# A change to a kernel

A Trainium2 kernel in raw Bass. Each change is traced through the code before it is run; then its result is given, and at the end why.

## The inputs

The reference program's inputs, by name, type and shape:

~~~text
L0_attn_x: float32 [8, 512, 128]
L0_attn_w_qkv: float32 [128, 384]
L0_attn_w_out: float32 [128, 128]
L0_attn_b_out: float32 [128]
L0_ffn_w_gate: float32 [352, 128]
L0_ffn_w_up: float32 [352, 128]
L0_ffn_w_down: float32 [128, 352]
L1_attn_Wq: float32 [128, 128]
L1_attn_bq: float32 [128]
L1_attn_Wk: float32 [128, 128]
L1_attn_bk: float32 [128]
L1_attn_Wv: float32 [128, 128]
L1_attn_bv: float32 [128]
L1_attn_Wo: float32 [128, 128]
L1_attn_bo: float32 [128]
L1_ffn_Wr1: float32 [128, 32]
L1_ffn_br1: float32 [32]
L1_ffn_Wr2: float32 [32, 8]
L1_ffn_br2: float32 [8]
L1_ffn_Ws1: float32 [128, 512]
L1_ffn_bs1: float32 [512]
L1_ffn_Ws2: float32 [512, 128]
L1_ffn_bs2: float32 [128]
L1_ffn_We1: float32 [8, 128, 512]
L1_ffn_be1: float32 [8, 512]
L1_ffn_We2: float32 [8, 512, 128]
L1_ffn_be2: float32 [8, 128]
~~~

## The kernel

This version passes the check below. Parts that the changes do not touch are left out, as marked.

~~~python
import concourse.bass as bass
from concourse import mybir
from concourse.alu_op_type import AluOpType as ALU
from contextlib import ExitStack
FP32 = mybir.dt.float32
BF16 = mybir.dt.bfloat16
I32 = mybir.dt.int32
U32 = mybir.dt.uint32
ACT = mybir.ActivationFunctionType
AX = mybir.AxisListType
P = 128
B, T = 8, 512
NT = T // P
NH, HD = 16, 8
NP = 3
NQK = NP * NP - 1
HALF = NQK * HD
VW = HD + 1
HG = 4
NG = NH // HG
NB = NG // 2
F0 = 352
FC = [(0, 128), (128, 128), (256, 96)]
QB = 16
NE, FE = 9, 512
EC = FE // P
EPS = 1e-5
SCALE = 1.0 / float(HD) ** 0.5
NRING, NACC, NMX = 2, 2, 2
NEX = 3
NPAIR = NH * NT // 2
SLOTS = NG * NT
LEAD = 3
XT_SLOT, QK_SLOT, HT_SLOT = 6, 8, 12
# ... lines 35 to 39 left out
TWO_ONES = 1.0 + 127 * 2.0 ** -16
def head(g, j):
    return (g // 2 * HG + j) * 2 + g % 2
def main_rows(u):
    return slice(u * HALF, u * HALF + HALF)
def rest_rows(u):
    return slice(HALF - HD, HALF) if u else slice(HALF, HALF + HD)
def max_row(u, a):
    return HALF - HD - 2 + a if u else HALF + HD + a
def score_rows(u):
    return slice(0, P) if u else slice(0, HALF + HD + 2)
class Ring:
    def __init__(self, banks, ahead, turn, last):
        self.banks = banks
        self.uses = {"ahead": ahead, "turn": turn, "last": last}
        self.index = {part: {name: n for n, name in enumerate(names)} for part, names in self.uses.items()}
    def count(self, part, bank, until=None):
        n = len(self.uses[part]) if until is None else until
        return len(range(bank, n, self.banks))
    def at(self, part, it, name):
        n = self.index[part][name]
        bank = n % self.banks
        before = self.count(part, bank, n)
        if part != "ahead":
            before = it * self.count("turn", bank) + (self.count("ahead", bank) + before)
        return bank, before
    def start(self, part, it, bank):
        return 0 if part == "ahead" else it * self.count("turn", bank) + self.count("ahead", bank)
def maxima_of_chunk(e, c):
    r = []
    for layer, by_expert, before in ((0, M0_BY_EXPERT, M0_IN_PROJECTION), (1, M1_BY_EXPERT, 0)):
        n, first = by_expert[e], before + sum(by_expert[:e])
        r += [(layer, first + i) for i in range(n * c // EC, n * (c + 1) // EC)]
    return r
def maxima_of_slot(k):
    first = 2 * (M0_IN_PROJECTION + sum(M0_BY_EXPERT))
    left, slots = 2 * NPAIR - first, M0_SLOT - 1
    n = [] if k == 0 or k >= M0_SLOT else range(first + left * (k - 1) // slots, first + left * k // slots)
    return [(i // (2 * NT) * 2 + i % 2, i // 2 % NT) for i in n]
def ring_uses():
    def ffn_up(t):
        return [("gate", t), ("up", t)]
    def attention_out(l, after_sums=(), after_oT=(), after_aT=()):
        return [*after_sums, *[("oT", l, t) for t in range(0, NT, 2)], *after_oT, ("aT", l), *after_aT, ("out", l)]
    def turn(last):
        r = [] if last else ["xT0", "q0", "k0"]
        r += ["hT0", "hT1", "hT2", "down"]
        if last:
            r += attention_out(0) + ["xT1"]
        else:
            r += attention_out(0, ["xqT", "v0"], ffn_up(0), ffn_up(1)) + ffn_up(2) + ffn_up(3) + ["xT1"]
        r += ["v1", "q1", "k1", "r1", ("H", 0, 0), "lg"]
        for e in range(NE):
            if e == 3:
                r += ["wT"]
            for c in range(EC):
                if (e, c) == M1_CHUNK:
                    r += ["m1"]
                if (e, c) != (0, 0):
                    r += [("H", e, c)]
        for k in range(SLOTS):
            if k == M0_SLOT and not last:
                r += ["m0"]
            r += [] if last else [("T", *tile) for tile in maxima_of_slot(k)]
        return r + attention_out(1)
    def lead():
        return [("E", 0, k, i) for k in range(LEAD) for i in range(HG // 2)]
    def pairs(last):
        r = [("E", 0, k, i) for k in range(LEAD, SLOTS) for i in range(HG // 2)]
        r += [] if last else [("M", 0, pair) for pair in range(M0_IN_PROJECTION)]
        for e in range(NE):
            for c in range(EC):
                r += [("M", *m) for m in maxima_of_chunk(e, c) if m[0] == 1 or not last]
        r += [("E", 1, k, i) for k in range(SLOTS) for i in range(HG // 2)]
        return r if last else r + lead()
    ahead = ["xT0", "q0", "k0", "v0", "wg", "wu", "wd", "xqT"]
    for t in range(NT):
# ... lines 117 to 119 left out
    for e in range(NE):
        acc += (["mb"] if e == 3 else []) + ([("o", e - 1)] if e else [])
    acc += [("o", NE - 1)] + [("pv", 1, n) for n in range(NB)]
    return (Ring(NRING, ahead, turn(False), turn(True)), Ring(NACC, [], acc, acc),
            Ring(NMX, [("M", 0, pair) for pair in range(NPAIR)] + lead(), pairs(False), pairs(True)))
def two_layers(nc, x, w_qkv, w_out0, b_out0, w_gate, w_up, w_down, wqT, wkT, wvT, woT, bq, bk, bv, bo,
# ... lines 126 to 128 left out
    with ctx:
        def sb(name, shape, dt=FP32):
            return ctx.enter_context(nc.sbuf_tensor(name, shape, dt))
        def sem(name):
            return ctx.enter_context(nc.semaphore(name))
# ... lines 134 to 156 left out
        qk_f = sb("qk_f", [P, 2, T])
# ... lines 158 to 175 left out
        NQ = T // QB
# ... lines 177 to 180 left out
        gsum, gpair, e2, tg = sb("gsum", [P, NT]), sb("gpair", [P, NT, 2]), sb("e2", [P, NT]), sb("tg", [P, NT, 2])
        wa, wb = sb("wa", [P, NT, 8]), sb("wb", [P, NT, 8])
        w9 = sb("w9", [P, NT, NE])
        w9T = r1_sb[0:NE, :]
        rb = [ctx.enter_context(nc.psum_tensor(f"ring{i}", [P, 512], FP32)) for i in range(NRING)]
        acc = [ctx.enter_context(nc.psum_tensor(f"sums{i}", [P, 512], FP32)) for i in range(NACC)]
        mx = [ctx.enter_context(nc.psum_tensor(f"mx{i}", [P, 2, 512], FP32)) for i in range(NMX)]
        ring_full = [sem(f"ring_full{i}") for i in range(NRING)]
        ring_free = [sem(f"ring_free{i}") for i in range(NRING)]
        acc_free = [sem(f"acc_free{i}") for i in range(NACC)]
        mx_full = [sem(f"mx_full{i}") for i in range(NMX)]
        mx_free = [sem(f"mx_free{i}") for i in range(NMX)]
        weights_in, fp4_in = sem("weights_in"), sem("fp4_in")
        qkv0_in = sem("qkv0_in")
        consts_set, vec_set = sem("consts_set"), sem("vec_set")
        fp4_done, ones_set = sem("fp4_done"), sem("ones_set")
        x_in, x_used = sem("x_in"), sem("x_used")
        var_ready = [sem("var_ready0"), sem("var_ready1")]
        rstd_ready = [sem("rstd_ready0"), sem("rstd_ready1")]
        xn_ready = [sem("xn_ready0"), sem("xn_ready1")]
        res_ready = sem("res_ready")
        qk_split, p3_ready = sem("qk_split"), sem("p3_ready")
        scratch_out = sem("scratch_out")
        stack_in = [[sem(f"stack_in{l}_{hp}") for hp in range(NH // 2)] for l in range(2)]
        rest_in = [sem("rest_in0"), sem("rest_in1")]
        nm_row_in = [sem("nm_row_in0"), sem("nm_row_in1")]
        low_rows_in = sem("low_rows_in")
        pv_done = sem("pv_done")
        xq_ready, h_ready = sem("xq_ready"), sem("h_ready")
        lgd_ready, le_ready, gd_ready, e2_ready = sem("lgd_ready"), sem("le_ready"), sem("gd_ready"), sem("e2_ready")
        w9_ready = sem("w9_ready")
        mb_done, o_done = sem("mb_done"), sem("o_done")
        macc_free = sem("macc_free")
        N_WEIGHT_DMAS, N_FP4_DMAS, N_STORES, N_STACK, N_ROWS = 17, 7, 16 * 8, 16 * 4, 16 * 4
        def wait(eng, s, value):
            if type(value) is not int or value > 0:
                eng.wait_ge(s, value)
        def nth(l, b):
            if l == 0:
                return b * 2 if type(b) is not int or b > 0 else 1
            return b * 2 + 3 if type(b) is not int else b * 2 + 2
        def read_out(eng, part, it, name):
            bank, before = ring.at(part, it, name)
            eng.wait_ge(ring_free[bank], before + 1)
        def pair_read_out(eng, part, it, name):
            bank, before = mxs.at(part, it, name)
            eng.wait_ge(mx_free[bank], before + 1)
        def sums_read_out(eng, part, it, name):
            bank, before = accs.at(part, it, name)
            eng.wait_ge(acc_free[bank], before + 2)
        def slots_before(l, b):
            return b * (2 * SLOTS) + l * SLOTS
        def ex_buffer(l, k):
            return (2 + k + (1 - l) * SLOTS) % NEX
        block = ctx.enter_context(nc.Block())
        x_rows, out_rows = x.rearrange("b t c -> (b t) c"), out.rearrange("b t c -> (b t) c")
        @block.sync
        def _(sp):
            for dst, src in [(x_sb[:, :, :], None), (wqkv_sb[:, :], w_qkv), (wo_sb[0][:, :], w_out0), (wo_sb[1][:, :], woT),
                             (bo_sb[0][:, :], b_out0.partition_broadcast(P)),
                             (wq1_sb[:, :], wqT), (wk1_sb[:, :], wkT), (wv1_sb[:, :], wvT),
                             (bqk_sb[:, 0:1], bq.rearrange("(p a) -> p a", a=1)),
                             (bqk_sb[:, 1:2], bk.rearrange("(p a) -> p a", a=1)),
                             (bv_sb[:, :], bv.partition_broadcast(P)),
                             (wr1_sb[:, :], wr1), (br1_sb[:, :], br1.rearrange("(p a) -> p a", a=1)),
                             (wr2_sb[:, :], wr2), (br2_sb[:, :], br2.partition_broadcast(P)),
                             (b1_sb[:, :], b1), (b2_sb[:, :], b2)]:
                if src is None:
                    sp.dma_start(dst, x[0].rearrange("(t p) c -> p t c", p=P)).then_inc(x_in, 16)
                elif src is w_qkv:
                    sp.dma_start(dst, src).then_inc(qkv0_in, 16)
                else:
                    sp.dma_start(dst, src).then_inc(weights_in, 16)
            registers = []
            def fixed(value):
                if type(value) is int:
                    return value
                register = sp.alloc_register(f"fixed{len(registers)}")
                registers.append(register)
                sp.reg_mov(register, value)
                return sp.snap(register)
            def x_values(b):
                return fixed(b), fixed(b * T)
            def load_x(values):
                used, row = values
                sp.wait_ge(x_used, used)
                sp.wait_ge(xn_ready[0], used)
                sp.dma_start(x_sb[:, :, :], x_rows[bass.ds(row, T), :].rearrange("(t p) c -> p t c", p=P)).then_inc(x_in, 16)
            def stack_values(l, b):
                return fixed(nth(l, b)), fixed(nth(l, b) * N_STORES)
            def store_parts(l, values):
                split, stored = values
                sp.wait_ge(qk_split, split)
                sp.wait_ge(p3_ready, split)
                by_row = scratch[l].rearrange("m h (d n) t -> m (h d) n t", n=NQK)
                last_row = rest[l].rearrange("m h d t -> m (h d) t")
                for i in range(NP):
                    n = slice(NP * i, min(NP * i + NP, NQK))
                    width = n.stop - n.start
                    sp.dma_start(by_row[0, :, n, :], parts[:, i:i + 1, 0, :].broadcast_to([P, width, T])).then_inc(scratch_out, 16)
                    sp.dma_start(by_row[1, :, n, :], parts[:, 0:width, 1, :]).then_inc(scratch_out, 16)
                for m in range(2):
                    sp.dma_start(last_row[m], parts[:, NP - 1, m, :]).then_inc(scratch_out, 16)
                sp.wait_ge(scratch_out, stored)
            def load_stacks(l, first, last):
                for h in range(first, last):
                    for m, dst in ((1, ks[l]), (0, qs[l])):
                        sp.dma_start(dst[main_rows(h % 2), h, :], scratch[l, m, h]).then_inc(stack_in[l][h // 2], 16)
                for m, dst in ((1, ks[l]), (0, qs[l])):
                    for u in range(2):
                        heads = slice(first + u, last, 2)
                        sp.dma_start(dst[rest_rows(u), heads, :], rest[l, m, heads].rearrange("h d t -> d h t")).then_inc(rest_in[l], 16)
            def read_out_values(part, it, name):
                bank, before = ring.at(part, it, name)
                return ring_free[bank], fixed(before + 1)
            def load_max_rows(l, values):
                sp.wait_ge(*values)
                max_rows_of(l, 0, NH, nm_row_in[l])
            def max_rows_of(l, first, last, done):
                for a in range(2):
                    for u in range(2):
                        r = max_row(u, a)
                        sp.dma_start(qs[l][r:r + 1, first + u:last:2, :], nm_hl[u:last - first:2, a, :]).then_inc(done, 16)
            def turn(it, part):
                last = part == "last"
                if not last:
                    next_x, stacks0 = x_values(it + 1), stack_values(0, it + 1)
                    rows0 = read_out_values(part, it, "m0")
                    half_done, all_done = fixed(slots_before(0, it) + SLOTS // 2), fixed(slots_before(1, it))
                stacks1, rows1 = stack_values(1, it), read_out_values(part, it, "m1")
                if not last:
                    load_x(next_x)
                    store_parts(0, stacks0)
                    sp.wait_ge(pv_done, half_done)
                    load_stacks(0, 0, NH // 2)
                    sp.wait_ge(pv_done, all_done)
                    load_stacks(0, NH // 2, NH)
                store_parts(1, stacks1)
                load_stacks(1, 0, NH)
                load_max_rows(1, rows1)
                if not last:
                    load_max_rows(0, rows0)
            sp.wait_ge(ones_set, 4)
            store_parts(0, stack_values(0, 0))
            load_stacks(0, 0, NH // 2)
            load_stacks(0, NH // 2, NH)
            sp.dma_start(w1_sb[:, :, :], w1).then_inc(weights_in, 16)
            sp.dma_start(w2_sb[:, :, :, :], w2).then_inc(weights_in, 16)
            sp.wait_ge(ones_set, 8)
            for name, first, done in (("m0_low", 0, low_rows_in), ("m0_high", NH // 2, nm_row_in[0])):
                sp.wait_ge(*read_out_values("ahead", 0, name))
                max_rows_of(0, first, first + NH // 2, done)
            with sp.Fori(0, B - 1) as it:
                turn(it, "turn")
            turn(B - 1, "last")
        @block.gpsimd
        def _(pool):
            pool.memset(work[:, :], 0.0).then_inc(consts_set, 1)
            pool.memset(ident[:, :], 0.0).then_inc(consts_set, 1)
            pool.dma_start(bo_sb[1][:, :], bo.partition_broadcast(P)).then_inc(macc_free, 16)
            pool.wait_ge(consts_set, 2)
            pool.affine_select(out=ident[:, :], in_=ident[:, :], compare_op=ALU.not_equal, fill=1.0,
                               base=0, pattern=[[-1, P]], channel_multiplier=1).then_inc(consts_set, 1)
            pool.iota(iota8[:, :], pattern=[[1, 8]], base=0, channel_multiplier=0,
                      allow_small_or_imprecise_dtypes=True).then_inc(consts_set, 1)
            pool.memset(minus_half[:, :], -0.5).then_inc(consts_set, 1)
            pool.wait_ge(consts_set, 5)
            def rstd_of(l, b):
                pool.wait_ge(var_ready[l], b + 1)
                pool.tensor_tensor(rstd[:, :], veps[:, :], minus_half[:, :], ALU.pow).then_inc(rstd_ready[l], 1)
            def residual0(b):
                for t in range(NT):
                    last = pool.tensor_tensor(acc0[:, t, :], x_sb[:, t, :], bo_sb[0][:, :], ALU.add)
                last.then_inc(x_used, 1)
            def residual1(b):
                pool.wait_ge(macc_free, b * 16 + 16)
                for t in range(NT):
                    last = pool.tensor_tensor(macc[:, t, :], x1[:, t, :], bo_sb[1][:, :], ALU.add)
                last.then_inc(res_ready, 1)
            def third_part(l, b):
                pool.wait_ge(qk_split, nth(l, b))
                for m in range(2):
                    last = pool.tensor_tensor(parts[:, 2, m, :], qk_f[:, m, :], parts[:, 1, m, :], ALU.subtract)
                last.then_inc(p3_ready, 1)
            def store_out(part, it):
                read_out(pool, part, it, ("out", 1))
                pool.dma_start(out_rows[bass.ds(it * T, T), :].rearrange("(t p) c -> p t c", p=P), macc[:, :, :]).then_inc(macc_free, 16)
            def set_ones(l):
                for n, (rows, first, value) in enumerate([(qs[l][0:HALF], 1, 0.0), (ks[l][0:32], 1, 0.0),
                                                          (ks[l][32:HALF], 1, TWO_ONES), (ks[l][HALF:HALF + 32], 0, TWO_ONES)]):
                    pool.memset(rows[:, first:NH:2, :].bitcast(FP32), value).then_inc(ones_set, 1)
                    pool.wait_ge(ones_set, l * 4 + n + 1)
            rstd_of(0, 0)
            pool.wait_ge(rstd_ready[0], 1)
            set_ones(0)
            third_part(0, 0)
            pool.wait_ge(p3_ready, 1)
            set_ones(1)
            pool.wait_ge(weights_in, 16 * N_WEIGHT_DMAS)
            residual0(0)
            with pool.Fori(0, B - 1) as it:
                rstd_of(0, it + 1)
                third_part(0, it + 1)
                rstd_of(1, it)
                residual0(it + 1)
                residual1(it)
                third_part(1, it)
                store_out("turn", it)
            rstd_of(1, B - 1)
            residual1(B - 1)
            third_part(1, B - 1)
            store_out("last", B - 1)
            pool.wait_ge(macc_free, 16 * B + 16)
        @block.scalar
        def _(act):
            def from_ring(part, it, name):
                bank, before = ring.at(part, it, name)
                act.wait_ge(ring_full[bank], before + 1)
                return rb[bank], ring_free[bank]
            def copy_out(part, it, name, dst, rows=P, width=T):
                bank, free = from_ring(part, it, name)
                act.copy(dst, bank[0:rows, 0:width]).then_inc(free, 1)
            def values0(part, it):
                bank, free = from_ring(part, it, "v0")
                if part != "ahead":
                    act.wait_ge(pv_done, slots_before(1, it))
                act.copy(vs[0][:, :, :, VW:VW + HD].rearrange("p t h d -> p (t h) d"),
                         bank[:, :].rearrange("p (n d) -> p n d", d=HD)).then_inc(free, 1)
            def gates(part, it, t):
                bank, free = from_ring(part, it, ("gate", t))
                if t >= 2:
                    read_out(act, part, it, ("up", t - 2))
                act.activation(sg[:, t % 2, :], bank[:, 0:F0], ACT.Silu).then_inc(free, 1)
            def qk_out(l, part, it, b):
                wait(act, p3_ready, nth(l, b) - 1)
                for m, name in ((0, f"q{l}"), (1, f"k{l}")):
                    bank, free = from_ring(part, it, name)
                    if l == 0:
                        act.copy(qk_f[:, m, :], bank[:, :]).then_inc(free, 1)
                    else:
                        act.activation(qk_f[:, m, :], bank[:, :], ACT.Identity, bias=bqk_sb[:, m:m + 1]).then_inc(free, 1)
            def ffn_hidden(part, it, chunks):
                for c in chunks:
                    n = FC[c][1]
                    copy_out(part, it, f"hT{c}", hqT[0:n, c, :], rows=n)
            def buffer_free(l, b, k):
                if type(b) is not int or slots_before(l, b) + k >= NEX:
                    act.wait_ge(pv_done, slots_before(l, b) + (k - (NEX - 1)))
            def exponentials(l, part, it, b, k):
                if l == 1 and k == 1:
                    act.wait_ge(o_done, it * NE + NE)
                elif l == 0 or k >= NEX:
                    buffer_free(l, b, k)
                for i in range(HG // 2):
                    bank, before = mxs.at(part, it, ("E", l, k, i))
                    act.wait_ge(mx_full[bank], before + 1)
                    act.activation(ex[:, ex_buffer(l, k), 2 * i:2 * i + 2, :], mx[bank][:, :, :], ACT.Exp, scale=SCALE).then_inc(mx_free[bank], 1)
            def turn(it, part):
                last = part == "last"
                for k in range(LEAD, SLOTS):
                    if k == XT_SLOT + 1 and not last:
                        copy_out(part, it, "xT0", xnT[0][:, :])
                    if k == QK_SLOT + 1 and not last:
                        qk_out(0, part, it, it + 1)
                    if k == HT_SLOT + 1:
                        ffn_hidden(part, it, (0, 1))
                    if k == HT_SLOT + 3:
                        ffn_hidden(part, it, (2,))
                    exponentials(0, part, it, it, k)
                if last:
                    copy_out(part, it, ("aT", 0), attT[:, :])
                    copy_out(part, it, "xT1", xnT[1][:, :])
                else:
                    copy_out(part, it, "xqT", xqT[:, :])
                    values0(part, it)
                    gates(part, it, 0)
                    copy_out(part, it, ("aT", 0), attT[:, :])
                    gates(part, it, 1)
                    gates(part, it, 2)
                    gates(part, it, 3)
                    copy_out(part, it, "xT1", xnT[1][:, :])
                qk_out(1, part, it, it)
                bank, free = from_ring(part, it, "r1")
                act.activation(r1_sb[:, :], bank[0:32, :], ACT.Relu, bias=br1_sb[:, 0:1]).then_inc(free, 1)
                for e in range(NE):
                    if e == 0:
                        act.wait_ge(pv_done, slots_before(1, it))
                    if e == 3:
                        copy_out(part, it, "wT", w9T[:, :], rows=NE)
                    if e >= 2:
                        act.wait_ge(o_done, it * NE + (e - 1))
                    for c in range(EC):
                        bank, free = from_ring(part, it, ("H", e, c))
                        act.activation(ex[:, e % 2, c, :], bank[:, :], ACT.Silu, bias=b1_sb[:, e * EC + c:e * EC + c + 1]).then_inc(free, 1)
                    if e == 0:
                        act.wait_ge(lgd_ready, it + 1)
                        act.activation(le[:, :, :], le[:, :, :], ACT.Exp).then_inc(le_ready, 1)
                    if e == 1:
                        act.wait_ge(gd_ready, it + 1)
                        act.activation(e2[:, :], e2[:, :], ACT.Tanh, scale=0.25).then_inc(e2_ready, 1)
                for k in range(SLOTS):
                    exponentials(1, part, it, it, k)
                if not last:
                    exponentials(0, part, it, it + 1, 0)
                    exponentials(0, part, it, it + 1, 1)
                copy_out(part, it, ("aT", 1), attT[:, :])
                if not last:
                    exponentials(0, part, it, it + 1, 2)
            act.wait_ge(consts_set, 1)
            for a, w in ((0, w_gate), (3, w_up)):
                for c, (f, n) in enumerate(FC):
                    act.dma_start(work[0:n, (a + c) * P:(a + c + 1) * P], w[f:f + n, :]).then_inc(fp4_in, 16)
            act.dma_start(work[:, 6 * P:6 * P + F0], w_down).then_inc(fp4_in, 16)
            copy_out("ahead", 0, "xT0", xnT[0][:, :])
            qk_out(0, "ahead", 0, 0)
            values0("ahead", 0)
            for name, dst in (("wg", wgT), ("wu", wuT)):
                copy_out("ahead", 0, name, dst[:, :], width=F0)
            bank, free = from_ring("ahead", 0, "wd")
            act.copy(wdT[:, 0:2, :], bank[:, 0:2 * P].rearrange("p (c n) -> p c n", c=2))
            act.copy(wdT[0:FC[2][1], 2, :], bank[0:FC[2][1], 2 * P:3 * P]).then_inc(free, 1)
            copy_out("ahead", 0, "xqT", xqT[:, :])
            for t in range(NT):
                gates("ahead", 0, t)
            for k in range(LEAD):
                exponentials(0, "ahead", 0, 0, k)
            act.wait_ge(weights_in, 16 * N_WEIGHT_DMAS)
            with act.Fori(0, B - 1) as it:
                turn(it, "turn")
            turn(B - 1, "last")
        @block.vector
        def _(dve):
            def from_ring(part, it, name):
                bank, before = ring.at(part, it, name)
                dve.wait_ge(ring_full[bank], before + 1)
                return rb[bank], ring_free[bank]
            def norm_stats(l, b):
                src = x_sb if l == 0 else x1
                if l == 0:
                    dve.wait_ge(x_in, b * 16 + 16)
                for t in range(NT):
                    dve.bn_stats(stats[:, t, :], src[:, t, :])
                dve.drain()
                for t in range(NT):
                    dve.bn_aggr(mv[:, t, :], stats[:, t, :])
                dve.drain()
                dve.tensor_scalar(veps[:, :], mv[:, :, 1], EPS, None, ALU.add).then_inc(var_ready[l], 1)
            def norm_apply(l, b):
                src = x_sb if l == 0 else x1
                dve.wait_ge(rstd_ready[l], b + 1)
                for t in range(NT):
                    last = dve.tensor_scalar(xn[l][:, t, :], src[:, t, :], mv[:, t, 0:1], rstd[:, t:t + 1], ALU.subtract, ALU.mult)
                last.then_inc(xn_ready[l], 1)
            def split_qk(l, part, it, b):
                wait(dve, scratch_out, (nth(l, b) - 1) * N_STORES)
                read_out(dve, part, it, f"k{l}")
                dve.tensor_copy(parts[:, 0, :, :], qk_f[:, :, :])
                dve.drain()
                dve.tensor_tensor(qk_f[:, :, :], qk_f[:, :, :], parts[:, 0, :, :], ALU.subtract)
                dve.drain()
                dve.tensor_copy(parts[:, 1, :, :], qk_f[:, :, :]).then_inc(qk_split, 1)
            def values1(part, it):
                bank, free = from_ring(part, it, "v1")
                dve.tensor_tensor(vs[1][:, :, :, VW:VW + HD], bank[:, :].rearrange("p (t h d) -> p t h d", t=NT, d=HD),
                                  bv_sb[:, :].rearrange("p (h d) -> p h d", d=HD).unsqueeze(1).broadcast_to([P, NT, NH, HD]),
                                  ALU.add).then_inc(free, 1)
            def quantize(dst, src, n):
                nb = n // QB
                s3, d3 = src.rearrange("p (k q) -> p k q", q=QB), dst.rearrange("p (k q) -> p k q", q=QB)
                e2d = binade[:, 0:n]
                def each(a):
                    return a[:, 0:nb].unsqueeze(2).broadcast_to([P, nb, QB])
# ... lines 553 to 571 left out
            def quantize_x(b):
                dve.drain()
                quantize(xq[:, :, :].rearrange("p t c -> p (t c)"), xn[0][:, :, :].rearrange("p t c -> p (t c)"), T).then_inc(xq_ready, 1)
            def ffn_up(part, it, t):
                read_out(dve, part, it, ("gate", t))
                bank, free = from_ring(part, it, ("up", t))
                dve.tensor_tensor(h_sb[:, t, :], sg[:, t % 2, :], bank[:, 0:F0], ALU.mult).then_inc(free, 1)
            def ffn_down(part, it, b):
                bank, free = from_ring(part, it, "down")
                dve.wait_ge(x_used, b + 1)
                a = acc0[:, :, :].rearrange("p t c -> p (t c)")
                dve.tensor_tensor(a, a, bank[:, :], ALU.add).then_inc(free, 1)
            def maxima(l, part, it, pair):
                h, t = pair // NT * 2, pair % NT
                bank, before = mxs.at(part, it, ("M", l, pair))
                dve.wait_ge(mx_full[bank], before + 1)
                dve.tensor_reduce(nm[l][:, t, h:h + 2], mx[bank][:, :, :], AX.X, ALU.max, negate=True).then_inc(mx_free[bank], 1)
            def tile_maxima(part, it, h, t):
                bank, free = from_ring(part, it, ("T", h, t))
                dve.tensor_reduce(nm[0][:, t, h:h + 1], bank[:, :], AX.X, ALU.max, negate=True).then_inc(free, 1)
            def max_rows(l, part, it, b):
                if l == 1:
                    dve.wait_ge(nm_row_in[0], b * N_ROWS + N_ROWS)
                else:
                    wait(dve, nm_row_in[1], b * N_ROWS)
                split_rows(part, it, f"m{l}", NH)
            def split_rows(part, it, name, rows):
                bank, free = from_ring(part, it, name)
                dve.tensor_copy(nm_hl[0:rows, 0, :], bank[0:rows, :])
                dve.drain()
                dve.tensor_tensor(nm_hl[0:rows, 1, :], bank[0:rows, :], nm_hl[0:rows, 0, :], ALU.subtract).then_inc(free, 1)
            def sums_out(l, part, it, n):
                dve.wait_ge(pv_done, slots_before(l, it) + (n + 1) * (2 * NT))
                bank = accs.at(part, it, ("pv", l, n))[0]
                dve.tensor_copy(pv_sb[:, n, :], acc[bank][:, :]).then_inc(acc_free[bank], 1)
            def attention_out(l, part, it):
                for t in range(0, NT, 2):
                    bank, free = from_ring(part, it, ("oT", l, t))
                    heads = bank[:, :].rearrange("p (i c) -> p i c", c=32)[:, :, 0:2 * VW].rearrange("p i (q c) -> p i q c", c=VW)
                    r = rden[:, t:t + 2, :].rearrange("p t (i q) -> p (t i) q", q=2)
                    dve.reciprocal(r, heads[:, :, :, HD])
                    dve.drain()
                    dve.tensor_tensor(att[:, t:t + 2, :].rearrange("p t (i q d) -> p (t i) q d", q=2, d=HD), heads[:, :, :, 0:HD],
                                      r.unsqueeze(3).broadcast_to([P, NH, 2, HD]), ALU.mult).then_inc(free, 1)
            def add_projection(l, part, it):
                bank, free = from_ring(part, it, ("out", l))
                res, dst = (acc0, x1) if l == 0 else (macc, macc)
                dve.tensor_tensor(dst[:, :, :].rearrange("p t c -> p (t c)"), res[:, :, :].rearrange("p t c -> p (t c)"),
                                  bank[:, :], ALU.add).then_inc(free, 1)
            def router(part, it):
                bank, free = from_ring(part, it, "lg")
                dve.tensor_tensor(lg[:, :, :], bank[:, 0:NT * 8].rearrange("p (t e) -> p t e", e=8),
                                  br2_sb[:, :].unsqueeze(1).broadcast_to([P, NT, 8]), ALU.add).then_inc(free, 1)
                dve.drain()
                for t in range(NT):
                    dve.max(lsort[:, t, :], lg[:, t, :])
                dve.drain()
                dve.tensor_tensor(le[:, :, :], lsort[:, :, :], lsort[:, :, 0:1].broadcast_to([P, NT, 8]), ALU.subtract).then_inc(lgd_ready, 1)
# ... lines 630 to 642 left out
            def router_weights(part, it):
                dve.wait_ge(e2_ready, it + 1)
                dve.tensor_scalar(tg[:, :, 0], e2[:, :], 0.5, 0.5, ALU.mult, ALU.add)
                dve.tensor_scalar(tg[:, :, 1], e2[:, :], -0.5, 0.5, ALU.mult, ALU.add)
                dve.drain()
                for t in range(NT):
                    dve.tensor_scalar(wa[:, t, :], iota8[:, :], lidxf[:, t, 0:1], tg[:, t, 0:1], ALU.is_equal, ALU.mult)
                    dve.tensor_scalar(wb[:, t, :], iota8[:, :], lidxf[:, t, 1:2], tg[:, t, 1:2], ALU.is_equal, ALU.mult)
                dve.drain()
                dve.tensor_tensor(w9[:, :, 1:NE], wa[:, :, :], wb[:, :, :], ALU.add).then_inc(w9_ready, 1)
            def add_expert(part, it, e):
                dve.drain()
                if e == 0:
                    dve.wait_ge(res_ready, it + 1)
                dve.wait_ge(o_done, it * NE + (e + 1))
                bank = accs.at(part, it, ("o", e))[0]
                for t in range(NT):
                    last = dve.scalar_tensor_tensor(macc[:, t, :], acc[bank][:, t * P:(t + 1) * P], w9[:, t, e:e + 1],
                                                    macc[:, t, :], ALU.mult, ALU.add)
                last.then_inc(acc_free[bank], 1)
            def turn(part, it):
                last = part == "last"
                def hidden(t):
                    quantize(h_sb[:, t, :], h_sb[:, t, :], F0).then_inc(h_ready, 1)
                if not last:
                    norm_stats(0, it + 1)
                hidden(0)
                if not last:
                    norm_apply(0, it + 1)
                hidden(1)
                hidden(2)
                hidden(3)
                if not last:
                    split_qk(0, part, it, it + 1)
                    quantize_x(it + 1)
# ... lines 678 to 680 left out
                attention_out(0, part, it)
                if not last:
                    ffn_up(part, it, 0)
                    maxima(0, part, it, 0)
# ... lines 685 to 687 left out
                norm_stats(1, it)
                if not last:
                    ffn_up(part, it, 2)
                norm_apply(1, it)
                if not last:
                    ffn_up(part, it, 3)
                if not last:
                    maxima(0, part, it, 1)
                values1(part, it)
                if not last:
                    for pair in range(2, M0_IN_PROJECTION):
                        maxima(0, part, it, pair)
                split_qk(1, part, it, it)
                router(part, it)
                for e in range(NE):
# ... lines 703 to 712 left out
                    for c in range(EC):
                        if (e, c) == M1_CHUNK:
                            max_rows(1, part, it, it)
                        for l, pair in maxima_of_chunk(e, c):
                            if l == 1 or not last:
                                maxima(l, part, it, pair)
                    if e >= 1:
                        add_expert(part, it, e - 1)
                add_expert(part, it, NE - 1)
                for k in range(SLOTS):
                    if not last:
                        if k == M0_SLOT:
                            max_rows(0, part, it, it + 1)
                        for tile in maxima_of_slot(k):
                            tile_maxima(part, it, *tile)
                    if k == 2 * NT:
                        sums_out(1, part, it, 0)
                sums_out(1, part, it, 1)
                attention_out(1, part, it)
                add_projection(1, part, it)
            def quantize_weights(n):
                start, width = n * 3 * P, min(3 * P, 6 * P + F0 - n * 3 * P)
                quantize(work[:, start:start + width], work[:, start:start + width], width).then_inc(fp4_done, 1)
            for l in range(2):
                dve.memset(vs[l][:, :, :, :], 0.0)
            dve.drain()
            for l in range(2):
                dve.memset(vs[l][:, :, :, VW + HD:2 * VW], 1.0)
            for bank in range(NACC):
                dve.memset(acc[bank][:, :], 0.0).then_inc(acc_free[bank], 1)
            dve.memset(w9[:, :, 0:1], 1.0).then_inc(vec_set, 1)
            norm_stats(0, 0)
            norm_apply(0, 0)
            dve.wait_ge(fp4_in, 16 * N_FP4_DMAS)
            dve.wait_ge(consts_set, 5)
            quantize_weights(0)
            split_qk(0, "ahead", 0, 0)
            quantize_weights(1)
            quantize_weights(2)
            quantize_x(0)
            for pair in range(2):
                maxima(0, "ahead", 0, pair)
            for t in range(NT):
                ffn_up("ahead", 0, t)
                maxima(0, "ahead", 0, t + 2)
            for pair in range(NT + 2, NPAIR):
                if pair == NPAIR // 2 + 2:
                    split_rows("ahead", 0, "m0_low", NH // 2)
                maxima(0, "ahead", 0, pair)
            dve.wait_ge(low_rows_in, N_ROWS)
            split_rows("ahead", 0, "m0_high", NH // 2)
            dve.wait_ge(weights_in, 16 * N_WEIGHT_DMAS)
            with dve.Fori(0, B - 1) as it:
                turn("turn", it)
            turn("last", B - 1)
        @block.tensor
        def _(pe):
            def to_ring(part, it, name):
                bank, before = ring.at(part, it, name)
                wait(pe, ring_free[bank], before)
                return rb[bank], ring_full[bank]
            def transpose_tiles(part, it, name, src, cols=P):
                bank, full = to_ring(part, it, name)
                for t in range(NT):
                    last = pe.transpose(bank[0:cols, t * P:(t + 1) * P], src(t), ident[:, :])
                last.then_inc(full, 1)
            def product(part, it, name, lhsT, rhs, rows=P, width=T):
                bank, full = to_ring(part, it, name)
                pe.matmul(bank[0:rows, 0:width], lhsT, rhs, start=True, stop=True).then_inc(full, 1)
            def token_product(part, it, name, src, w, width=P):
                bank, full = to_ring(part, it, name)
                for t in range(NT):
                    last = pe.matmul(bank[:, t * width:(t + 1) * width], src[:, t * P:(t + 1) * P], w, start=True, stop=True)
                last.then_inc(full, 1)
            def norm0(part, it, b):
                pe.wait_ge(xn_ready[0], b + 1)
                transpose_tiles(part, it, "xT0", lambda t: xn[0][:, t, :])
            def qk0(part, it):
                read_out(pe, part, it, "xT0")
                product(part, it, "q0", wqkv_sb[:, 0:P], xnT[0][:, :])
                product(part, it, "k0", wqkv_sb[:, P:2 * P], xnT[0][:, :])
            def v0(part, it):
                token_product(part, it, "v0", xnT[0], wqkv_sb[:, 2 * P:3 * P])
            def quantized_x(part, it, b):
                pe.wait_ge(xq_ready, b + 1)
                transpose_tiles(part, it, "xqT", lambda t: xq[:, t, :])
            def gate(part, it, t):
                if t == 0:
                    read_out(pe, part, it, "xqT")
                product(part, it, ("gate", t), xqT[:, t * P:(t + 1) * P], wgT[:, :], width=F0)
            def up(part, it, t):
                product(part, it, ("up", t), xqT[:, t * P:(t + 1) * P], wuT[:, :], width=F0)
            def ffn_up(part, it, t):
                gate(part, it, t)
                up(part, it, t)
            def ffn_hidden(part, it, chunks):
                pe.wait_ge(h_ready, it * NT + NT)
                for c in chunks:
                    f, n = FC[c]
                    transpose_tiles(part, it, f"hT{c}", lambda t: h_sb[:, t, f:f + n], cols=n)
            def ffn_down(part, it, b):
                read_out(pe, part, it, "hT2")
                bank, full = to_ring(part, it, "down")
                for t in range(NT):
                    for c, (f, n) in enumerate(FC):
                        last = pe.matmul(bank[:, t * P:(t + 1) * P], hqT[0:n, c, t * P:(t + 1) * P], wdT[0:n, c, :],
                                         start=c == 0, stop=c == len(FC) - 1)
                last.then_inc(full, 1)
            def to_pair(part, it, name):
                bank, before = mxs.at(part, it, name)
                wait(pe, mx_free[bank], before)
                return mx[bank], mx_full[bank]
            def maxima(l, part, it, b, pair):
                hp, t = pair // NT, pair % NT
                if t == 0:
                    pe.wait_ge(stack_in[l][hp], (b + 1) * N_STACK)
                bank, full = to_pair(part, it, ("M", l, pair))
                products(l, bank[:, 0, :], 2 * hp, t)
                products(l, bank[:, 1, :], 2 * hp + 1, t).then_inc(full, 1)
            def products(l, bank, h, t):
                r = main_rows(h % 2)
                return pe.matmul(bank, qs[l][r, h, t * P:(t + 1) * P], ks[l][r, h, :], start=True, stop=True)
            def tile_maxima(part, it, h, t):
                if (h % 2, t) == (0, 0):
                    pe.wait_ge(stack_in[0][h // 2], (it + 2) * N_STACK)
                bank, full = to_ring(part, it, ("T", h, t))
                products(0, bank[:, :], h, t).then_inc(full, 1)
            def max_rows(l, part, it):
                if l == 0:
                    for t in (NT - 2, NT - 1):
                        read_out(pe, part, it, ("T", NH - 1, t))
                else:
                    for pair in (NPAIR - 2, NPAIR - 1):
                        pair_read_out(pe, part, it, ("M", l, pair))
                transpose_tiles(part, it, f"m{l}", lambda t: nm[l][:, t, :], cols=NH)
            def first_max_rows(name, first, last_pair):
                for pair in (last_pair - 1, last_pair):
                    pair_read_out(pe, "ahead", 0, ("M", 0, pair))
                transpose_tiles("ahead", 0, name, lambda t: nm[0][:, t, first:first + NH // 2], cols=NH // 2)
            def to_sums(part, it, name):
                bank, before = accs.at(part, it, name)
                pe.wait_ge(acc_free[bank], before + 1)
            def weighted_sums(l, part, it, k):
                g, s = k // NT, k % NT
                n, q = g // 2, g % 2
                if q == 0 and s == 0:
                    to_sums(part, it, ("pv", l, n))
                bank = accs.at(part, it, ("pv", l, n))[0]
                if l == 1 or k >= LEAD:
                    pair_read_out(pe, part, it, ("E", l, k, HG // 2 - 1))
                else:
                    pe.wait_ge(mx_free[NMX - 1], mxs.start(part, it, NMX - 1) + (k + 1 - LEAD))
                values = vs[l][:, :, :, :].rearrange("p t h c -> p (t h c)")
                for j in range(HG):
                    start = (s * NH + head(g, j)) * (2 * VW) + (1 - q) * VW
                    last = pe.matmul(acc[bank][32 * j:32 * j + 2 * VW, :], values[:, start:start + 2 * VW], ex[:, ex_buffer(l, k), j, :],
                                     start=q == 0 and s == 0, stop=q == 1 and s == NT - 1, tile_position=(0, 32 * j))
                last.then_inc(pv_done, 1)
            def scores(l, bank, k, j):
                h, s = head(k // NT, j), k % NT
                r = score_rows(h % 2)
                return pe.matmul(bank, ks[l][r, h, s * P:(s + 1) * P], qs[l][r, h, :], start=True, stop=True)
            def score_pair(l, part, it, k, i):
                bank, full = to_pair(part, it, ("E", l, k, i))
                scores(l, bank[:, 0, :], k, 2 * i)
                scores(l, bank[:, 1, :], k, 2 * i + 1).then_inc(full, 1)
            def slot_scores(l, part, it, k):
                for i in range(HG // 2):
                    score_pair(l, part, it, k, i)
# ... lines 882 to 899 left out
            def output_biases(part, it):
                read_out(pe, part, it, "wT")
                to_sums(part, it, "mb")
                bank = accs.at(part, it, "mb")[0]
                for t in range(NT):
                    last = pe.matmul(acc[bank][:, t * P:(t + 1) * P], w9T[:, t * P:(t + 1) * P], b2_sb[:, :], start=True, stop=True)
                last.then_inc(mb_done, 1)
            def expert_hidden(part, it, e, c):
                product(part, it, ("H", e, c), w1_sb[:, e, c * P:(c + 1) * P], xnT[1][:, :])
            def expert_out(part, it, e, t):
                if t == 0:
                    to_sums(part, it, ("o", e))
                    read_out(pe, part, it, ("H", e, EC - 1))
                bank = accs.at(part, it, ("o", e))[0]
                for c in range(EC):
                    last = pe.matmul(acc[bank][:, t * P:(t + 1) * P], ex[:, e % 2, c, t * P:(t + 1) * P], w2_sb[:, e, c, :],
                                     start=c == 0, stop=c == EC - 1)
                if t == NT - 1:
                    last.then_inc(o_done, 1)
            def turn(part, it):
# ... lines 920 to 922 left out
                for k in range(LEAD, SLOTS):
                    if k == XT_SLOT and not last_turn:
                        norm0(part, it, it + 1)
                    if k == QK_SLOT and not last_turn:
                        qk0(part, it)
                    if k == HT_SLOT:
# ... lines 929 to 937 left out
                if last_turn:
                    attention_out(0, part, it)
                else:
                    attention_out(0, part, it, [lambda: quantized_x(part, it, it + 1), lambda: v0(part, it)],
                                  [lambda: ffn_up(part, it, 0)],
# ... lines 943 to 948 left out
                transpose_tiles(part, it, "xT1", lambda t: xn[1][:, t, :])
                for pair in [] if last_turn else range(NT - 1, M0_IN_PROJECTION):
                    maxima(0, part, it, it + 1, pair)
                read_out(pe, part, it, "xT1")
# ... lines 953 to 959 left out
                for e in range(NE):
# ... lines 961 to 963 left out
                    for c in range(EC):
                        if (e, c) == M1_CHUNK:
                            max_rows(1, part, it)
                        pairs = [(l, pair) for l, pair in maxima_of_chunk(e, c) if l == 1 or not last_turn]
                        for l, pair in pairs[:len(pairs) // 2]:
                            maxima(l, part, it, it if l else it + 1, pair)
                        if (e, c) != (0, 0):
                            expert_hidden(part, it, e, c)
                        for l, pair in pairs[len(pairs) // 2:]:
                            maxima(l, part, it, it if l else it + 1, pair)
                        if (e, c) == (3, 0):
                            output_biases(part, it)
# ... lines 976 to 984 left out
                for k in range(SLOTS):
                    if k == M0_SLOT and not last_turn:
                        max_rows(0, part, it)
                    if k >= 1:
                        slot_scores(1, part, it, k)
                    if not last_turn:
                        for tile in maxima_of_slot(k):
                            tile_maxima(part, it, *tile)
                    if k >= 1:
                        weighted_sums(1, part, it, k - 1)
                if not last_turn:
                    pe.wait_ge(rest_in[0], (it + 2) * (2 * N_STACK))
                    pe.wait_ge(nm_row_in[0], it * N_ROWS + 2 * N_ROWS)
                    slot_scores(0, part, it, 0)
                weighted_sums(1, part, it, SLOTS - 1)
                if last_turn:
                    attention_out(1, part, it)
                else:
                    attention_out(1, part, it, [lambda: score_pair(0, part, it, 1, 0)],
                                  [lambda: score_pair(0, part, it, 1, 1)], [lambda: score_pair(0, part, it, 2, 0)])
                    score_pair(0, part, it, 2, 1)
            pe.wait_ge(consts_set, 5)
            pe.wait_ge(qkv0_in, 16)
            norm0("ahead", 0, 0)
            qk0("ahead", 0)
            v0("ahead", 0)
            pe.wait_ge(vec_set, 1)
            for n, (name, a) in enumerate((("wg", 0), ("wu", 3))):
                pe.wait_ge(fp4_done, n + 1)
                bank, full = to_ring("ahead", 0, name)
                for c, (f, n) in enumerate(FC):
                    last = pe.transpose(bank[:, f:f + n], work[0:n, (a + c) * P:(a + c + 1) * P], ident[0:n, 0:n])
                last.then_inc(full, 1)
            pe.wait_ge(fp4_done, 3)
            bank, full = to_ring("ahead", 0, "wd")
            for c, (f, n) in enumerate(FC):
                last = pe.transpose(bank[0:n, c * P:(c + 1) * P], work[:, 6 * P + f:6 * P + f + n], ident[:, :])
            last.then_inc(full, 1)
            quantized_x("ahead", 0, 0)
            for pair in range(2):
                maxima(0, "ahead", 0, 0, pair)
            read_out(pe, "ahead", 0, "wd")
            for t in range(NT):
                ffn_up("ahead", 0, t)
                maxima(0, "ahead", 0, 0, t + 2)
            for pair in range(NT + 2, NPAIR):
                if pair == NPAIR // 2 + 1:
                    first_max_rows("m0_low", 0, NPAIR // 2 - 1)
                maxima(0, "ahead", 0, 0, pair)
            first_max_rows("m0_high", NH // 2, NPAIR - 1)
            pe.wait_ge(rest_in[0], 2 * N_STACK)
            pe.wait_ge(low_rows_in, N_ROWS)
            for k in range(LEAD):
                slot_scores(0, "ahead", 0, k)
            pe.wait_ge(weights_in, 16 * N_WEIGHT_DMAS)
            with pe.Fori(0, B - 1) as it:
                turn("turn", it)
            turn("last", B - 1)
def kernel(**inputs):
    import numpy as np
    import concourse.bacc as bacc
    from concourse.bass_utils import run_bass_kernel_spmd
    def a(name):
        return np.asarray(inputs[name])
    arrays = {
        "x": a("L0_attn_x"),
        "w_qkv": a("L0_attn_w_qkv"), "w_out0": a("L0_attn_w_out"), "b_out0": a("L0_attn_b_out"),
        "w_gate": a("L0_ffn_w_gate"), "w_up": a("L0_ffn_w_up"), "w_down": a("L0_ffn_w_down"),
        "wqT": a("L1_attn_Wq").T, "wkT": a("L1_attn_Wk").T, "wvT": a("L1_attn_Wv").T, "woT": a("L1_attn_Wo").T,
        "bq": a("L1_attn_bq"), "bk": a("L1_attn_bk"), "bv": a("L1_attn_bv"), "bo": a("L1_attn_bo"),
        "wr1": a("L1_ffn_Wr1"), "br1": a("L1_ffn_br1"), "wr2": a("L1_ffn_Wr2"), "br2": a("L1_ffn_br2"),
        "w1": np.concatenate([a("L1_ffn_Ws1")[None], a("L1_ffn_We1")]).transpose(1, 0, 2),
        "b1": np.concatenate([a("L1_ffn_bs1")[None], a("L1_ffn_be1")]).reshape(NE * EC, P).T,
        "w2": np.concatenate([a("L1_ffn_Ws2")[None], a("L1_ffn_We2")]).reshape(NE, EC, P, P).transpose(2, 0, 1, 3),
        "b2": np.concatenate([a("L1_ffn_bs2")[None], a("L1_ffn_be2")]),
    }
    arrays = {name: np.ascontiguousarray(v) for name, v in arrays.items()}
    nc = bacc.Bacc("TRN2", target_bir_lowering=False, num_devices=1)
    args = {name: nc.dram_tensor(name, v.shape, FP32, kind="ExternalInput").ap() for name, v in arrays.items()}
    scratch = nc.dram_tensor("scratch", (2, 2, NH, HALF, T), BF16, kind="Internal").ap()
    rest = nc.dram_tensor("rest", (2, 2, NH, HD, T), BF16, kind="Internal").ap()
    out = nc.dram_tensor("out", (B, T, P), FP32, kind="ExternalOutput").ap()
    two_layers(nc, **args, scratch=scratch, rest=rest, out=out)
    r = run_bass_kernel_spmd(nc, [arrays], core_ids=[0])
    return r.results[0]["out"]
~~~

## The check

Each version is built for the chip and then run in the instruction-level simulator with its race detector on. The run must end, and the outputs must be finite and agree with the reference within bounds. A version can fail by a data race, a semaphore race, a deadlock, NaN or inf, wrong values, a read of memory that it has not written, or a refusal by the build. The simulator fills memory that was never written with NaN and refuses most reads of bytes that still belong to an earlier tile. The race detector takes semaphore waits and drains, with what follows from them, as order. Queue order serves between TensorE's matmuls and transposes, except in the row-tile case below; on another engine it does not order a compute instruction's write after an earlier compute instruction's read, whatever the distance. It also counts as data races, when nothing orders them, two engines on one PSUM bank and 32-partition quadrant, reads included; two matmuls from different row tiles of one tiling mode into one bank and quadrant; and two Pool instructions in which different Q7 cores both read or both write the same 16 partitions, the cores being counted from each operand's start partition. A wait on an engine's compute instruction covers its earlier compute instructions. Most reads of SBUF or PSUM bytes last written under another tensor's name are refused, padding included.

## Change 1, to the kernel above

~~~diff
--- before.py
+++ after.py
@@ -330,7 +330,7 @@
             for name, first, done in (("m0_low", 0, low_rows_in), ("m0_high", NH // 2, nm_row_in[0])):
                 sp.wait_ge(*read_out_values("ahead", 0, name))
                 max_rows_of(0, first, first + NH // 2, done)
-            with sp.Fori(0, B - 1) as it:
+            for it in range(B - 1):
                 turn(it, "turn")
             turn(B - 1, "last")
         @block.gpsimd
@@ -378,7 +378,7 @@
             set_ones(1)
             pool.wait_ge(weights_in, 16 * N_WEIGHT_DMAS)
             residual0(0)
-            with pool.Fori(0, B - 1) as it:
+            for it in range(B - 1):
                 rstd_of(0, it + 1)
                 third_part(0, it + 1)
                 rstd_of(1, it)
@@ -505,7 +505,7 @@
             for k in range(LEAD):
                 exponentials(0, "ahead", 0, 0, k)
             act.wait_ge(weights_in, 16 * N_WEIGHT_DMAS)
-            with act.Fori(0, B - 1) as it:
+            for it in range(B - 1):
                 turn(it, "turn")
             turn(B - 1, "last")
         @block.vector
@@ -762,7 +762,7 @@
             dve.wait_ge(low_rows_in, N_ROWS)
             split_rows("ahead", 0, "m0_high", NH // 2)
             dve.wait_ge(weights_in, 16 * N_WEIGHT_DMAS)
-            with dve.Fori(0, B - 1) as it:
+            for it in range(B - 1):
                 turn("turn", it)
             turn("last", B - 1)
         @block.tensor
@@ -1037,7 +1037,7 @@
             for k in range(LEAD):
                 slot_scores(0, "ahead", 0, k)
             pe.wait_ge(weights_in, 16 * N_WEIGHT_DMAS)
-            with pe.Fori(0, B - 1) as it:
+            for it in range(B - 1):
                 turn("turn", it)
             turn("last", B - 1)
 def kernel(**inputs):
~~~

### Trace

1. The hunks in order.
 - SP: `with sp.Fori(0, B - 1) as it` becomes `for it in range(B - 1)`. It touches `x_in`, `scratch_out`, `stack_in`, `rest_in`, `nm_row_in`, `parts`, `scratch`.
 - Pool: same edit, around `rstd_of`, `third_part`, residuals and `store_out` (`qk_f`, `parts`, `p3_ready`).
 - Activation: same edit, around `turn` (`qk_f`, ring and mx banks).
 - Vector: same edit (`parts`, `qk_split`, `acc`, maxima).
 - TensorE: same edit (ring, sums and mx banks).
 In all five, `it` changes from a runtime value to a Python int 0..6.

2. Does bank and count arithmetic alter? `Ring.at` computes `it * self.count("turn", bank) + (...)`, and the int gives the same number. `fixed` returns an int unchanged, and `bass.ds(it * T, T)` gives rows 0, 512, ..., 3072. These close by equal values.

3. Which helpers branch on the type? `wait` skips only a value of 0 or less, which any semaphore already meets. `buffer_free` drops its wait only if `slots_before(l, b) + k < NEX`. In trip 0, layer 0 starts at k = 3, so it still waits; layer 1 has at least 16. Both close. The third is `nth`.

4. `nth(0, b)`: a runtime b gives `b * 2`, and an int b > 0 gives the same. For it = 0, b = 1 gives 2; for it = 6, b = 7 gives 14. Layer 0 closes.

5. `nth(1, b)`: a runtime b gives `b * 2 + 3`, an int gives `b * 2 + 2`. What is the true ordinal? Vector does one split ahead (`qk_split` = 1), then per trip `split_qk(0, ..., it + 1)` and `split_qk(1, ..., it)`. Trip 0 reaches 2 then 3; trip 3 reaches 8 then 9; trip 6 reaches 14 then 15. The last turn has only layer 1 and reaches 16 = 7 * 2 + 2. So the int form is right only for the last turn. Trips 0, 3 and 6 now get 2, 8 and 14 where 3, 9 and 15 are the ordinals.

6. SP in trip 0. `store_parts(0, ...)` waits 2, 2 and `scratch_out` ≥ 256. After the layer 0 loads and `pv_done` ≥ 16, `store_parts(1, ...)` waits `qk_split` ≥ 2 and `p3_ready` ≥ 2, both already met. Eight stores read `parts` and write `scratch[1]` and `rest[1]`. Does `sp.wait_ge(scratch_out, stored)` hold the loads? `stored` is 2 * 128 = 256, met before these stores; their completion brings 384. `load_stacks(1, 0, NH)` then reads `scratch[1]` with no wait on the writes. The Trainium skill's DMA page says that a DMA reading what an earlier DMA writes must wait on its completion semaphore, since the same queue does not order them. This is a DRAM race on every schedule.

7. Does something order `parts`? Vector's `split_qk(1, ..., 0)` waits `scratch_out` ≥ (2 - 1) * 128 = 128, long met, and then writes `parts[:, 0, :, :]`. The layer 1 stores that read `parts` no longer follow `qk_split` = 3, and Vector's wait does not cover them. Read and write are unordered.

8. Pool: `third_part(1, 0)` waits `qk_split` ≥ 2, then reads `qk_f` and `parts[:, 1]` and writes `parts[:, 2]`. Vector raises 3 only after `dve.tensor_copy(parts[:, 1, :, :], ...)`. Nothing in that wait separates the two engines. Activation's `qk_out(1, ...)` waits `p3_ready` ≥ 1, where 2 marks the end of Pool's layer 0 read of `qk_f`. More unordered pairs of the same kind.

9. Could a semaphore race or a stop come first? Vector's next layer 0 split, b = 2, waits (4 - 1) * 128 = 384, which is exactly all stores through layer 1 of trip 0. SP's next stores wait `qk_split` ≥ 4, which comes after that Vector wait, so they cannot fill the 384. The low thresholds only pass early, so no engine is held for ever. Both close.

10. Could the unwritten DRAM be reported instead? In trip 0 `scratch[1]` has no earlier writer, so a load landing before the stores would read unwritten bytes, and stale parts would give wrong values. The unordered store and load exist whichever lands first, so the race is certain and those effects depend on timing.

11. Weighing: the certain and earliest fault is in trip 0, the layer 1 stores to `scratch[1]` and the loads from it, with the `parts` and `qk_f` pairs behind it. The forecast is a data race; an unwritten read is the second candidate.

Verdict before the run: it fails with a data race (chance of passing: 2 in 100).

### Result

The version failed with a data race.

~~~text
RaceCondition: Single-core race (core 0)
WRITE(qk_f) without proper synchronization with prior op READ(qk_f) which is Pool instruction #39, but this WRITE is only synchronized with Pool instructions through #30.
Prior Instruction I-1034 :  PL TensorTensor wait:S[qk_split]>=2 out=[dt.bfloat16@parts_set+2048:[[3072, 128], [1, 512]]] in=[dt.float32@qk_f_set:[[1024, 128], [1, 512]], dt.bfloat16@parts_set+1024:[[3072, 128], [1, 512]]] op=AluOpType.subtract 
Current Instruction I-1326 : ACT Activation wait:S[ring_full1]>=21 out=[dt.float32@qk_f_set:[[1024, 128], [1, 512]]] in=[dt.float32@ring1_set:[[512, 128], [1, 512]], dt.float32@bqk_sb_set:[[2, 128], [1, 1]], 1, 0] func=ActivationFunctionType.Identity  update:S[ring_free1]++1
~~~

## Trying a fix

Step 8 found it. Pool #39, nine instructions after `rstd_of(1, 0)` (#30), is the first subtract of `third_part(1, 0)`. Its `qk_split` >= 2 should be 3, so its read of `qk_f` is unordered with Activation's layer 1 write. `nth` must separate the last batch by value.

~~~diff
--- before.py
+++ after.py
@@ -219,5 +219,5 @@
             if l == 0:
                 return b * 2 if type(b) is not int or b > 0 else 1
-            return b * 2 + 3 if type(b) is not int else b * 2 + 2
+            return b * 2 + 2 if type(b) is int and b == B - 1 else b * 2 + 3
         def read_out(eng, part, it, name):
             bank, before = ring.at(part, it, name)
~~~

Layer 1 ordinals become 3, 5, ..., 15 for trips 0 to 6 and 16 for the last turn, as Vector's splits count them. That restores the thresholds in `store_parts`, `third_part`, `qk_out` and `split_qk` together, with the plain loops kept. Layer 0 is unchanged, and `wait` and `buffer_free` drop nothing needed. The remaining risk is a left-out line that branches on the type of `it`, which seems unlikely. Chance of passing: 93 in 100.

The patched version passed the check.

The run confirms that the value test in `nth` cures the fault with the loops still plain, though the patched version was not run on a chip. It restores the needed waits, adds no other order and gives up nothing of the change. That Pool #30 is `rstd_of(1, 0)` is inferred from the distance to #39; the message names neither helper. No run tested the `scratch[1]` and `parts` waits apart from the rest, and no other printed place needs mending.

## Why change 1 failed

Where nothing else orders two accesses, the threshold must reach the ordinal of the event that it waits for. `nth` took the type of `b` as the sign of the last turn, and only the runtime value of `Fori` kept that true in trips 0 to 6.

A chip is harmed too (not run): Pool may subtract stale or half-written data, and SP loads `scratch[1]` without waiting for its own stores.

The trace in hindsight. Step 5 decided it: ordinals 3, 9 and 15 against thresholds 2, 8 and 14. Step 8 has the reported Pool wait.

Step 8 is false where it counts Activation's wait, "where 2 marks the end of Pool's layer 0 read", among "More unordered pairs". That read is ordered before the q1 write through `rstd_of(1, 0)`; the unordered read is Pool's layer 1 one.

Step 11 is false in "earliest fault" for `scratch[1]`: the checker reported `qk_f` first. The missing wait on `scratch[1]` is real in the code, but no run reported it. The patched version has neither fault: in trip 0 Pool waits for `qk_split` >= 3 before its layer 1 read of `qk_f`, and SP for 3 * 128 = 384 before its layer 1 loads.

The result settles the doubt of steps 9 and 10: neither a stop nor an unwritten read came first.

To carry over. When a runtime loop is unrolled into a Python one, evaluate every helper that branches on the type of a value, for the first, middle and last trips, against the producer's ordinals. Then follow each threshold to every engine that waits on it.
